# A change to a kernel

A Trainium2 kernel in raw Bass. Each change is traced through the code before it is run; then its result is given, and at the end why.

## The inputs

From the reference program:

~~~python
kernel_name = 'mk_gnn_resnorm_d1_gnn_r16_9d0d69'
_drawn_inputs = setup_inputs
def setup_inputs(seed: int=0):
    np.random.seed(seed)
    _w = jnp.asarray
    def _rec_inputs():
        import jax
        import jax.numpy as jnp
        _gk = jax.random.key(seed)
        x = -0.0003713 + 1 * jax.random.normal(jax.random.fold_in(_gk, 1), (6250, 256), jnp.float32)
        src = jax.random.randint(jax.random.fold_in(_gk, 2), (100000,), 0, 6250, jnp.int32)
        dst = jax.random.randint(jax.random.fold_in(_gk, 3), (100000,), 0, 6250, jnp.int32)
        _o = jnp.argsort(dst, stable=True)
        src = src[_o]
        dst = dst[_o]
        return (x, src, dst)
    x, src, dst = _rec_inputs()
    def _L0_gnn_setup():
        import jax, jax.numpy as jnp
        import numpy as np
        N_NODES = 3125
        def _gcn_layer(h_in, W, b, src, dst, norm_edge, n_nodes):
            h = h_in @ W
            msg = h[src] * norm_edge[:, None]
            agg = jax.ops.segment_sum(msg, dst, num_segments=n_nodes)
            return agg + b
        key = jax.random.key(seed)
        ks = jax.random.split(key, 8)
        n, c_in, c_out = (N_NODES, 256, 256)
        hid = 2 * c_out
        E = 50000
        x = jax.random.normal(ks[0], (n, c_in), dtype=jnp.float32)
        edge_index = jax.random.randint(ks[1], (2, E), 0, n, dtype=jnp.int64)
        def glorot(k, fan_in, fan_out):
            s = jnp.sqrt(6.0 / (fan_in + fan_out)).astype(jnp.float32)
            return jax.random.uniform(k, (fan_in, fan_out), jnp.float32, -s, s)
        return {'x': x, 'edge_index': edge_index, 'W1': glorot(ks[2], c_in, hid), 'b1': jnp.zeros((hid,), jnp.float32), 'W2': glorot(ks[3], hid, hid), 'b2': jnp.zeros((hid,), jnp.float32), 'W3': glorot(ks[4], hid, c_out), 'b3': jnp.zeros((c_out,), jnp.float32)}
    _L0_gnn_all = _L0_gnn_setup()
    _L0_gnn_in = {k: v for k, v in _L0_gnn_all.items() if k in ('W1', 'b1', 'W2', 'b2', 'W3', 'b3')}
    del _L0_gnn_all
    return {'x': x, 'src': src, 'dst': dst, 'L0_gnn_W1': _L0_gnn_in['W1'], 'L0_gnn_b1': _L0_gnn_in['b1'], 'L0_gnn_W2': _L0_gnn_in['W2'], 'L0_gnn_b2': _L0_gnn_in['b2'], 'L0_gnn_W3': _L0_gnn_in['W3'], 'L0_gnn_b3': _L0_gnn_in['b3']}
def setup_inputs(seed=0):
    import zlib
    import numpy as np
    out = dict(_drawn_inputs(seed))
    spreads = {'L0_gnn_b1': (0.0, 0.267), 'L0_gnn_b2': (0.0, 0.1), 'L0_gnn_b3': (0.0, 0.1)}
    factors = {'L0_gnn_W1': 8.0}
    for name, (base, spread) in spreads.items():
        noise = np.random.default_rng([zlib.crc32(name.encode()), seed]).standard_normal(out[name].shape)
        drawn = base * np.exp(spread * noise) if base else spread * noise
        out[name] = jnp.asarray(drawn.astype(out[name].dtype))
    for name, factor in factors.items():
        out[name] = (out[name] * factor).astype(out[name].dtype)
    return out
~~~

## The kernel

This version passes the check below.

~~~python
from contextlib import ExitStack
import concourse.bass as bass
from concourse import mybir
from concourse.alu_op_type import AluOpType as ALU
F32 = mybir.dt.float32
BF16 = mybir.dt.bfloat16
I32 = mybir.dt.int32
ACT = mybir.ActivationFunctionType
AX = mybir.AxisListType
P = 128
SLOTS = 18
FRONT = 9
GROUPS = [range(0, 1), range(1, 3), range(3, 6), range(6, 9), range(9, 12), range(12, 15), range(15, 18)]
SURE = 16
ORDER = [*range(0, SURE - 1), *range(SURE, SLOTS), SURE - 1]
HOT_DVE = 29
HOT_ACT = 4
HOT = HOT_DVE + HOT_ACT
BIG = 1 << 20
LN_EPS = 1e-5
def gnn_program(nc, x, src, dst, W1, b1, W2, b2, W3, b3, out):
    N, C = x.shape
    E = src.shape[0]
    HID = W1.shape[1]
    T = -(-N // P)
    LAST = N - (T - 1) * P
    CH = -(-E // P)
    RA = -(-CH // P)
    COLS = RA * P
    WHOLE = E // P
    REST = E - WHOLE * P
    SWEEP = -(-CH // SLOTS)
    KC, KH = C // P, HID // P
    WIDTH = [C, HID, C]
    HSTEPS = -(-CH // (2 * HOT))
    XG = 7
    XSTEPS = T // XG
    X_BY = [(0, 1), (0, 2), (1, 1), (0, 3), (1, 2), (0, 4), (1, 3)]
    assert len(X_BY) == XSTEPS
    assert SWEEP * SLOTS <= COLS and CH + SLOTS <= COLS and 2 * HSTEPS * HOT <= COLS
    assert XG * XSTEPS == T and 1 < REST and 0 < LAST < P
    ctx = ExitStack()
    with ctx:
        def sb(name, shape, dt=F32):
            return ctx.enter_context(nc.sbuf_tensor(name, shape, dt))
        def sem(name):
            return ctx.enter_context(nc.semaphore(name))
        table = [nc.dram_tensor(f"table{i}", (T * P, w), F32).ap() for i, w in enumerate(WIDTH)]
        raw_src = sb("raw_src", [P, RA, P], I32)
        raw_dst = sb("raw_dst", [P, RA, P], I32)
        raw_next = sb("raw_next", [P, RA, P], I32)
        srcT = sb("srcT", [P, COLS], I32)
        dstT = sb("dstT", [P, COLS], I32)
        lo = sb("lo", [P, COLS], BF16)
        hi = sb("hi", [P, COLS], BF16)
        rows = sb("rows", [P, SLOTS, HID])
        dst_f = rows[:, 0:2, :].rearrange("p a b -> p (a b)")[:, 0:COLS]
        src_f = rows[:, 2:4, :].rearrange("p a b -> p (a b)")[:, 0:COLS]
        lo_i = rows[:, 4:6, :].rearrange("p a b -> p (a b)")[:, 0:COLS].bitcast(I32)
        hi_i = rows[:, 6:8, :].rearrange("p a b -> p (a b)")[:, 0:COLS].bitcast(I32)
        steps = rows[:, 8:12, :].rearrange("p a b -> p (a b)")[:, 0:P * HOT_DVE // 2].bitcast(BF16).rearrange(
            "p (j c) -> p j c", j=P)
        viol = rows[:, 12:14, :].rearrange("p a b -> p (a b)")[:, 0:COLS]
        before = rows[:, 14, 0:(T + 1) * RA].rearrange("p (t a) -> p t a", a=RA)
        few = sb("few", [P, P], I32)
        ids = sb("ids", [P, T * P], I32)
        row_i = sb("row_i", [P, 1], I32)
        row_f = sb("row_f", [P, 1])
        ident = sb("ident", [P, P])
        ones = sb("ones", [P, P])
        zeros = sb("zeros", [P, P], BF16)
        steps_f = sb("steps_f", [P, P], BF16)
        hot_v = [sb(f"hot_v{i}", [P, P + T, HOT_DVE], BF16) for i in range(2)]
        hot_a = [sb(f"hot_a{i}", [P, HOT_ACT, P + T], BF16) for i in range(2)]
        away = sb("away", [P, 2, HOT_ACT, P + T], BF16)
        deg = sb("deg", [P, T])
        root = sb("root", [P, T])
        dinv = sb("dinv", [P, T])
        ends = sb("ends", [P, RA])
        firsts = sb("firsts", [P, T + 1])
        counts = sb("counts", [P, T + 2])
        ctl = sb("ctl", [1, T + 2])
        moved = sb("moved", [1, T])
        odd = sb("odd", [1, 2, T])
        bad = sb("bad", [1, 3])
        base_i = sb("base_i", [1, T + 1], I32)
        need_i = sb("need_i", [1, T], I32)
        slot0_i = sb("slot0_i", [1, T + 1], I32)
        general_i = sb("general_i", [1, 1], I32)
        w1 = sb("w1", [P, KC, HID])
        w2 = sb("w2", [P, KH, HID])
        w3 = sb("w3", [P, KH, C])
        b1T = sb("b1T", [P, KH])
        b2T = sb("b2T", [P, KH])
        b3b = sb("b3b", [P, C])
        eps = sb("eps", [P, 1])
        xs = sb("xs", [P, T, C])
        idx = sb("idx", [P, SLOTS], I32)
        sel = sb("sel", [P, SLOTS, P])
        acc = sb("acc", [P, HID])
        agg = sb("agg", [P, HID])
        aggT = sb("aggT", [P, HID])
        hT = sb("hT", [P, HID])
        made = sb("made", [P, HID])
        res = sb("res", [P, C])
        y1 = sb("y1", [P, C])
        y2 = sb("y2", [P, C])
        y3 = sb("y3", [P, C])
        stats = sb("stats", [P, 6])
        mv = sb("mv", [P, 2])
        sd = sb("sd", [P, 1])
        rstd = sb("rstd", [P, 1])
        ps_acc = ctx.enter_context(nc.psum_tensor("ps_acc", [P, HID], F32))
        ps_T = ctx.enter_context(nc.psum_tensor("ps_T", [P, HID], F32))
        ps_h = ctx.enter_context(nc.psum_tensor("ps_h", [P, HID], F32))
        ps_o = ctx.enter_context(nc.psum_tensor("ps_o", [P, HID], F32))
        ps_e = [ctx.enter_context(nc.psum_tensor(f"ps_e{i}", [P, 512], F32)) for i in range(2)]
        ps_d = ctx.enter_context(nc.psum_tensor("ps_d", [P, 512], F32))
        cleared = sem("cleared")
        dst_in = sem("dst_in")
        next_in = sem("next_in")
        src_in = sem("src_in")
        dst_float = sem("dst_float")
        src_float = sem("src_float")
        src_turned = sem("src_turned")
        src_kept = sem("src_kept")
        split_i = sem("split_i")
        split_done = sem("split_done")
        steps_done = sem("steps_done")
        away_done = sem("away_done")
        ones_done = sem("ones_done")
        weights_in = sem("weights_in")
        x_in = sem("x_in")
        iota_done = sem("iota_done")
        ident_done = sem("ident_done")
        dve = sem("dve")
        edge_turned = sem("edge_turned")
        edge_kept = sem("edge_kept")
        hot_made_v = sem("hot_made_v")
        hot_made_a = sem("hot_made_a")
        hot_used = sem("hot_used")
        deg_done = sem("deg_done")
        counts_done = sem("counts_done")
        counts_in = sem("counts_in")
        root_done = sem("root_done")
        control_done = sem("control_done")
        dinv_done = sem("dinv_done")
        x_scaled = [sem("x_scaled_v"), sem("x_scaled_a")]
        table0_out = sem("table0_out")
        pool_step = sem("pool_step")
        act_step = sem("act_step")
        dve_step = sem("dve_step")
        front_idx = sem("front_idx")
        back_idx = sem("back_idx")
        front_ready = sem("front_ready")
        back_ready = sem("back_ready")
        landed = [sem(f"landed{g}") for g in range(len(GROUPS))]
        opened = sem("opened")
        front_used = sem("front_used")
        window_done = sem("window_done")
        sum_taken = sem("sum_taken")
        own_in = sem("own_in")
        res_in = sem("res_in")
        acc_used = sem("acc_used")
        agg_ready = sem("agg_ready")
        turned = sem("turned")
        aggT_ready = sem("aggT_ready")
        h_done = sem("h_done")
        hT_ready = sem("hT_ready")
        o_done = sem("o_done")
        made_ready = sem("made_ready")
        made_free = sem("made_free")
        stored = sem("stored")
        y_step = sem("y_step")
        var_ready = sem("var_ready")
        sd_ready = sem("sd_ready")
        y_ready = sem("y_ready")
        y3_free = sem("y3_free")
        y_stored = sem("y_stored")
        block = ctx.enter_context(nc.Block())
        def nth(phase, t):
            return phase * T + t
        def nth_window(phase, t, per, w):
            return (phase * T + t) * per + w
        @block.sync
        def _(sp):
            def edge_loads(to, of, shift, edges_in):
                cut = [(RA - 1) * P * P + shift, WHOLE * P + shift]
                q = WHOLE - (RA - 1) * P
                sp.dma_start(to[:, 0:RA - 1, :],
                             of[shift:cut[0]].rearrange("(a q p) -> q a p", q=P, p=P)).then_inc(edges_in, 16)
                sp.dma_start(to[0:q, RA - 1, :],
                             of[cut[0]:cut[1]].rearrange("(q p) -> q p", p=P)).then_inc(edges_in, 16)
                sp.dma_start(to[q:q + 1, RA - 1, 0:REST - shift],
                             of[cut[1]:E].rearrange("(q p) -> q p", q=1)).then_inc(edges_in, 16)
            sp.sem_inc(made_free, 1)
            sp.sem_inc(y3_free, 1)
            sp.wait_ge(cleared, 1)
            edge_loads(raw_dst, dst, 0, dst_in)
            sp.wait_ge(cleared, 2)
            edge_loads(raw_src, src, 0, src_in)
            sp.wait_ge(cleared, 3)
            edge_loads(raw_next, dst, 1, next_in)
            sp.wait_ge(cleared, 4)
            for g in range(XSTEPS):
                lo_t, hi_t = g * XG, (g + 1) * XG
                n = hi_t - lo_t - (g == XSTEPS - 1)
                sp.dma_start(xs[:, lo_t:lo_t + n, :],
                             x[lo_t * P:(lo_t + n) * P, :].rearrange("(t p) c -> p t c", p=P)).then_inc(x_in, 16)
            sp.dma_start(xs[0:LAST, T - 1, :], x[(T - 1) * P:N, :]).then_inc(x_in, 16)
            for g in range(XSTEPS):
                by, nth_of = X_BY[g]
                sp.wait_ge(x_scaled[by], nth_of)
                sp.dma_start(table[0][g * XG * P:(g + 1) * XG * P, :].rearrange("(t p) c -> p t c", p=P),
                             xs[:, g * XG:(g + 1) * XG, :]).then_inc(table0_out, 16)
            def phases(per):
                for phase in range(3):
                    width = WIDTH[phase]
                    if phase == 0:
                        sp.wait_ge(table0_out, 16 * XSTEPS)
                    else:
                        sp.wait_ge(stored, 16 * T * phase)
                    def own_rows(t):
                        sp.wait_ge(acc_used, nth(phase, t) + 1)
                        sp.dma_start(acc[:, 0:width], table[phase][bass.ds(t * P, P), :]).then_inc(own_in, 16)
                    def store(t):
                        sp.wait_ge(made_ready, nth(phase, t) + 1)
                        w = WIDTH[phase + 1]
                        sp.dma_start(table[phase + 1][bass.ds(t * P, P), :], made[:, 0:w]).then_inc(stored, 16)
                        sp.wait_ge(stored, 16 * nth(phase, t) + 16)
                        sp.sem_inc(made_free, 1)
                    def residual(t, n):
                        if not isinstance(t, int) or t > 0:
                            sp.wait_ge(y_step, 2 * t - 1)
                        sp.dma_start(res[0:n, :], x[bass.ds(t * P, n), :]).then_inc(res_in, 16)
                    def result(t, n):
                        sp.wait_ge(y_ready, t + 1)
                        sp.dma_start(out[bass.ds(t * P, n), :], y3[0:n, :]).then_inc(y_stored, 16)
                        sp.wait_ge(y_stored, 16 * t + 16)
                        sp.sem_inc(y3_free, 1)
                    own_rows(0)
                    if phase < 2:
                        with sp.Fori(1, T) as t:
                            own_rows(t)
                            store(t - 1)
                        store(T - 1)
                    else:
                        residual(0, P)
                        with sp.Fori(1, T - 1) as t:
                            own_rows(t)
                            residual(t, P)
                            result(t - 1, P)
                        own_rows(T - 1)
                        residual(T - 1, LAST)
                        result(T - 2, P)
                        result(T - 1, LAST)
                sp.wait_ge(stored, 16 * 2 * T)
                sp.wait_ge(y_stored, 16 * T)
            sp.wait_ge(control_done, 1)
            general = sp.value_load(general_i[0:1, 0:1], min_val=0, max_val=1)
            with sp.If(general == 0):
                phases(1)
            with sp.Else():
                phases(SWEEP)
        @block.gpsimd
        def _(pool):
            nc.gpsimd.iota(few[:, :], pattern=[[1, P]], base=0, channel_multiplier=0).then_inc(iota_done, 1)
            nc.gpsimd.iota(row_i[:, :], pattern=[[0, 1]], base=0, channel_multiplier=1).then_inc(iota_done, 1)
            nc.gpsimd.iota(ids[:, :], pattern=[[1, T * P]], base=0, channel_multiplier=0).then_inc(iota_done, 1)
            def gather(phase, k):
                g = next(i for i, s in enumerate(GROUPS) if k in s)
                pool.indirect_dma_start(
                    out=rows[:, k, 0:WIDTH[phase]], out_offset=None, in_=table[phase][:, :],
                    in_offset=bass.IndirectOffsetOnAxis(ap=idx[:, k:k + 1], axis=0)).then_inc(landed[g], 16)
            def gather_if(need, phase, k, at_least):
                g = next(i for i, s in enumerate(GROUPS) if k in s)
                with pool.If(need >= at_least):
                    gather(phase, k)
                with pool.Else():
                    pool.inc_swdge_sem([landed[g]], [16])
            def window(phase, v, need):
                pool.wait_ge(front_idx, v + 1)
                pool.sem_inc(pool_step, 1)
                if need is None:
                    gather(phase, 0)
                else:
                    gather_if(need, phase, 0, SLOTS)
                for k in range(1, FRONT):
                    gather(phase, k)
                pool.wait_ge(back_idx, v + 1)
                pool.sem_inc(pool_step, 1)
                for k in range(FRONT, SLOTS):
                    if need is None or k < SURE:
                        gather(phase, k)
                    else:
                        gather_if(need, phase, k, k)
            def phases(per):
                for phase in range(3):
                    if phase == 0:
                        pool.wait_ge(table0_out, 16 * XSTEPS)
                    else:
                        pool.wait_ge(stored, 16 * T * phase)
                    pool.sem_inc(pool_step, 1)
                    with pool.Fori(0, T) as t:
                        if per == 1:
                            need = pool.value_load(need_i[0:1, bass.ds(t, 1)], min_val=0, max_val=99)
                            window(phase, nth_window(phase, t, per, 0), need)
                        else:
                            with pool.Fori(0, per) as w:
                                window(phase, nth_window(phase, t, per, w), None)
            pool.wait_ge(control_done, 1)
            general = pool.value_load(general_i[0:1, 0:1], min_val=0, max_val=1)
            with pool.If(general == 0):
                phases(1)
            with pool.Else():
                phases(SWEEP)
        @block.vector
        def _(v_):
            v = nc.vector
            done = [0]
            def step(ins):
                done[0] += 1
                ins.then_inc(dve, 1)
                v_.wait_ge(dve, done[0])
            v.memset(raw_dst[:, RA - 1, :], -1).then_inc(cleared, 1)
            v.memset(raw_src[:, RA - 1, :], 0).then_inc(cleared, 1)
            v.memset(raw_next[:, RA - 1, :], BIG).then_inc(cleared, 1)
            v.memset(xs[:, T - 1, :], 0.0).then_inc(cleared, 1)
            v.memset(ones[:, :], 1.0)
            v.memset(eps[:, :], LN_EPS)
            v.memset(zeros[:, :], 0.0).then_inc(ones_done, 1)
            v_.wait_ge(iota_done, 2)
            step(v.tensor_copy(row_f[:, :], row_i[:, :]))
            v.tensor_scalar(ident[:, :], few[:, :], row_f[:, 0:1], None, ALU.is_equal).then_inc(ident_done, 1)
            step(v.tensor_copy(steps_f[:, :], few[:, :]))
            v.tensor_copy(steps[:, :, :], steps_f[:, :].unsqueeze(2).broadcast_to([P, P, HOT_DVE])).then_inc(steps_done, 1)
            v_.wait_ge(dst_in, 16 * 3)
            v.tensor_copy(dst_f, raw_dst[:, :, :].rearrange("p a b -> p (a b)")).then_inc(dst_float, 1)
            for a in range(RA):
                v_.wait_ge(edge_turned, a + 1)
                v.tensor_copy(dstT[:, a * P:(a + 1) * P], ps_e[a % 2][:, 0:P]).then_inc(edge_kept, 1)
            v_.wait_ge(edge_kept, RA)
            v.tensor_scalar(lo_i, dstT[:, :], P - 1, None, ALU.bitwise_and).then_inc(split_i, 1)
            step(v.tensor_scalar(hi_i, dstT[:, :], P.bit_length() - 1, None, ALU.arith_shift_right))
            v.tensor_copy(hi[:, :], hi_i).then_inc(split_done, 1)
            v_.wait_ge(split_done, 2)
            v_.wait_ge(steps_done, 1)
            with v_.Fori(0, HSTEPS) as i:
                for b in range(2):
                    v_.wait_ge(hot_used, 2 * i + b + 1)
                    c0 = (2 * i + b) * HOT
                    v.tensor_tensor(hot_v[b][:, 0:P, :], steps[:, :, :],
                                    lo[:, bass.ds(c0, HOT_DVE)].unsqueeze(1).broadcast_to([P, P, HOT_DVE]), ALU.is_equal)
                    v.tensor_tensor(hot_v[b][:, P:P + T, :], steps[:, 0:T, :],
                                    hi[:, bass.ds(c0, HOT_DVE)].unsqueeze(1).broadcast_to([P, T, HOT_DVE]),
                                    ALU.is_equal).then_inc(hot_made_v, 1)
            v_.wait_ge(deg_done, 1)
            v.tensor_scalar(deg[:, :], ps_d[:, 0:T], 1.0, None, ALU.add).then_inc(deg_done, 1)
            v_.wait_ge(root_done, 1)
            v.reciprocal(dinv[:, :], root[:, :]).then_inc(dinv_done, 1)
            v_.wait_ge(dinv_done, 1)
            v_.wait_ge(x_in, 16 * (XSTEPS + 1))
            for g in range(XSTEPS):
                if X_BY[g][0] == 0:
                    t0 = g * XG
                    v.tensor_tensor(xs[:, t0:t0 + XG, :], xs[:, t0:t0 + XG, :],
                                    dinv[:, t0:t0 + XG].unsqueeze(2).broadcast_to([P, XG, C]),
                                    ALU.mult).then_inc(x_scaled[0], 1)
            v_.wait_ge(next_in, 16 * 3)
            v.tensor_scalar(firsts[:, :], few[:, 0:T + 1], float(P), None, ALU.mult)
            step(v.tensor_copy(ends[:, :], raw_next[:, :, P - 2]))
            step(v.tensor_tensor(before, ends[:, :].unsqueeze(1).broadcast_to([P, T + 1, RA]),
                                 firsts[:, :].unsqueeze(2).broadcast_to([P, T + 1, RA]), ALU.is_lt))
            step(v.tensor_reduce(counts[:, 0:T + 1], before, AX.X, ALU.add))
            step(v.tensor_tensor(viol, raw_dst[:, :, :].rearrange("p a b -> p (a b)"),
                                 raw_next[:, :, :].rearrange("p a b -> p (a b)"), ALU.is_gt))
            v.tensor_reduce(counts[:, T + 1:T + 2], viol, AX.X, ALU.add).then_inc(counts_in, 1)
            v_.wait_ge(counts_done, 1)
            step(v.tensor_copy(ctl[:, :], ps_T[0:1, 0:T + 2]))
            step(v.tensor_tensor(moved[:, :], ctl[:, 1:T + 1], ctl[:, 0:T], ALU.subtract))
            v.tensor_scalar(odd[:, 0, :], moved[:, :], float(FRONT), None, ALU.is_lt)
            step(v.tensor_scalar(odd[:, 1, :], moved[:, :], float(SLOTS - 1), None, ALU.is_gt))
            step(v.tensor_reduce(bad[:, 0:1], odd[:, :, :].rearrange("p a b -> p (a b)"), AX.X, ALU.add))
            step(v.tensor_tensor(bad[:, 1:2], bad[:, 0:1], ctl[:, T + 1:T + 2], ALU.add))
            step(v.tensor_scalar(bad[:, 2:3], bad[:, 1:2], 0.0, None, ALU.is_gt))
            v.tensor_copy(general_i[:, :], bad[:, 2:3])
            v.tensor_copy(base_i[:, :], ctl[:, 0:T + 1])
            v.tensor_copy(need_i[:, 1:T], moved[:, 1:T])
            v.memset(need_i[:, 0:1], 99)
            v.tensor_copy(slot0_i[:, 1:T + 1], moved[:, :])
            v.memset(slot0_i[:, 0:1], 0).then_inc(control_done, 1)
            v_.wait_ge(control_done, 1)
            v_.wait_ge(iota_done, 3)
            v_.wait_ge(src_kept, RA)
            def prepare(n, t, base, part):
                if part == 0:
                    v_.wait_ge(front_used, n + 1)
                else:
                    v_.wait_ge(opened, n + 1)
                k = part * FRONT
                v.tensor_copy(idx[:, k:k + FRONT], srcT[:, bass.ds(base + k, FRONT)]).then_inc((front_idx, back_idx)[part], 1)
                v.tensor_tensor(sel[:, k:k + FRONT, :],
                                ids[:, bass.ds(t * P, P)].unsqueeze(1).broadcast_to([P, FRONT, P]),
                                dstT[:, bass.ds(base + k, FRONT)].unsqueeze(2).broadcast_to([P, FRONT, P]),
                                ALU.is_equal).then_inc((front_ready, back_ready)[part], 1)
            def take_sum(phase, n, tile, first):
                v_.wait_ge(window_done, n + 1)
                if first:
                    v_.wait_ge(own_in, 16 * (tile + 1))
                w = WIDTH[phase]
                v.tensor_tensor(acc[:, 0:w], ps_acc[:, 0:w], acc[:, 0:w], ALU.add).then_inc(sum_taken, 1)
            def finish(t, taken):
                v_.wait_ge(sum_taken, taken)
                v.scalar_tensor_tensor(y1[:, :], acc[:, 0:C], dinv[:, bass.ds(t, 1)], b3b[:, :], ALU.mult, ALU.add).then_inc(acc_used, 1)
                v_.wait_ge(acc_used, nth(2, t) + 2)
                v_.wait_ge(res_in, 16 * (t + 1))
                v.scalar_tensor_tensor(y2[:, :], y1[:, :], 0.0, res[:, :], ALU.max, ALU.add).then_inc(y_step, 1)
                v_.wait_ge(y_step, 2 * t + 1)
                v.bn_stats(stats[:, :], y2[:, :]).then_inc(y_step, 1)
                v_.wait_ge(y_step, 2 * t + 2)
                v_.sem_inc(dve_step, 1)
                v.bn_aggr(mv[:, :], stats[:, :]).then_inc(var_ready, 1)
                v_.wait_ge(sd_ready, t + 1)
                v.reciprocal(rstd[:, :], sd[:, :]).then_inc(var_ready, 1)
                v_.wait_ge(var_ready, 2 * t + 2)
                v_.wait_ge(y3_free, t + 1)
                v.tensor_scalar(y3[:, :], y2[:, :], mv[:, 0:1], rstd[:, 0:1], ALU.subtract, ALU.mult).then_inc(y_ready, 1)
            def base_of(t):
                return v_.value_load(base_i[0:1, bass.ds(t, 1)], min_val=0, max_val=CH - 1)
            def one_window():
                for phase in range(3):
                    base = base_of(0)
                    prepare(nth(phase, 0), 0, base, 0)
                    prepare(nth(phase, 0), 0, base, 1)
                    with v_.Fori(1, T) as t:
                        n = nth(phase, t)
                        base = base_of(t)
                        prepare(n, t, base, 0)
                        take_sum(phase, n - 1, n - 1, True)
                        prepare(n, t, base, 1)
                        if phase == 2:
                            finish(t - 1, n + 1)
                    n = nth(phase, T)
                    take_sum(phase, n - 1, n - 1, True)
                    if phase == 2:
                        finish(T - 1, n + 1)
            def sweeps():
                for phase in range(3):
                    with v_.Fori(0, T) as t:
                        tile = nth(phase, t)
                        def one(w, first):
                            n = nth_window(phase, t, SWEEP, w)
                            prepare(n, t, w * SLOTS, 0)
                            prepare(n, t, w * SLOTS, 1)
                            v_.wait_ge(sum_taken, n + 1)
                            take_sum(phase, n, tile, first)
                        one(0, True)
                        with v_.Fori(1, SWEEP) as w:
                            one(w, False)
                        if phase == 2:
                            finish(t, (tile + 1) * SWEEP + 1)
            general = v_.value_load(general_i[0:1, 0:1], min_val=0, max_val=1)
            with v_.If(general == 0):
                one_window()
            with v_.Else():
                sweeps()
        @block.scalar
        def _(act):
            act.wait_ge(src_in, 16 * 3)
            nc.scalar.activation(src_f, raw_src[:, :, :].rearrange("p a b -> p (a b)"), ACT.Copy).then_inc(src_float, 1)
            act.wait_ge(split_i, 1)
            nc.scalar.activation(lo[:, :], lo_i, ACT.Copy).then_inc(split_done, 1)
            act.wait_ge(next_in, 16 * 3)
            act.dma_start(w1[:, :, :], W1.rearrange("(k p) n -> p k n", p=P)).then_inc(weights_in, 16)
            act.dma_start(w2[:, :, :], W2.rearrange("(k p) n -> p k n", p=P)).then_inc(weights_in, 16)
            act.dma_start(w3[:, :, :], W3.rearrange("(k p) n -> p k n", p=P)).then_inc(weights_in, 16)
            act.dma_start(b3b[:, :], b3.rearrange("(a c) -> a c", a=1).broadcast_to([P, C])).then_inc(weights_in, 16)
            with nc.allow_non_contiguous_dma(reason="two bias vectors, one value to a partition"):
                act.dma_start(b1T[:, :], b1.rearrange("(m p) -> p m", p=P)).then_inc(weights_in, 16)
                act.dma_start(b2T[:, :], b2.rearrange("(m p) -> p m", p=P)).then_inc(weights_in, 16)
            act.wait_ge(split_done, 2)
            act.wait_ge(steps_done, 1)
            with act.Fori(0, HSTEPS) as i:
                for b in range(2):
                    act.wait_ge(hot_used, 2 * i + b + 1)
                    act.sem_inc(act_step, 1)
                    c0 = (2 * i + b) * HOT + HOT_DVE
                    for c in range(HOT_ACT):
                        nc.scalar.activation(away[:, b, c, 0:P], steps_f[:, :], ACT.Abs, bias=lo[:, bass.ds(c0 + c, 1)], scale=-1.0)
                        last = nc.scalar.activation(away[:, b, c, P:P + T], steps_f[:, 0:T], ACT.Abs,
                                                    bias=hi[:, bass.ds(c0 + c, 1)], scale=-1.0)
                    last.then_inc(away_done, 1)
                    act.wait_ge(away_done, 2 * i + b + 1)
                    nc.scalar.activation(hot_a[b][:, :, :], away[:, b, :, :], ACT.Relu, bias=ones[:, 0:1],
                                         scale=-1.0).then_inc(hot_made_a, 1)
            act.wait_ge(deg_done, 2)
            nc.scalar.activation(root[:, :], deg[:, :], ACT.Sqrt).then_inc(root_done, 1)
            act.wait_ge(dinv_done, 1)
            act.wait_ge(x_in, 16 * (XSTEPS + 1))
            for g in range(XSTEPS):
                if X_BY[g][0] == 1:
                    for t in range(g * XG, (g + 1) * XG):
                        ins = nc.scalar.activation(xs[:, t, :], xs[:, t, :], ACT.Copy, scale=dinv[:, t:t + 1])
                    ins.then_inc(x_scaled[1], 1)
            for a in range(RA):
                act.wait_ge(src_turned, a + 1)
                nc.scalar.activation(srcT[:, a * P:(a + 1) * P], ps_e[a % 2][:, 0:P], ACT.Copy).then_inc(src_kept, 1)
            act.sem_inc(acc_used, 1)
            act.wait_ge(weights_in, 16 * 6)
            def scale(phase, t, per):
                n = nth(phase, t)
                w = WIDTH[phase]
                act.wait_ge(sum_taken, (n + 1) * per + 1)
                act.sem_inc(act_step, 1)
                nc.scalar.activation(agg[:, 0:w], acc[:, 0:w], ACT.Copy, scale=dinv[:, bass.ds(t, 1)]).then_inc(agg_ready, 1)
                act.wait_ge(agg_ready, n + 1)
                act.sem_inc(acc_used, 1)
            def relu_T(ps, bias, n, sem_, at):
                for m in range(KH):
                    ins = nc.scalar.activation(hT[:, m * P:(m + 1) * P], ps[:, m * P:(m + 1) * P], ACT.Relu,
                                               bias=bias[:, m:m + 1])
                ins.then_inc(hT_ready, 1)
            def tile(phase, t, per):
                n = nth(phase, t)
                scale(phase, t, per)
                act.wait_ge(turned, n + 1)
                if phase == 0:
                    nc.scalar.activation(aggT[:, 0:C], ps_T[:, 0:C], ACT.Copy).then_inc(aggT_ready, 1)
                    act.wait_ge(h_done, t + 1)
                    relu_T(ps_h, b1T, n, h_done, t)
                else:
                    relu_T(ps_T, b2T, n, turned, n)
                w = WIDTH[phase + 1]
                act.wait_ge(o_done, n + 1)
                act.wait_ge(made_free, n + 1)
                act.sem_inc(act_step, 1)
                nc.scalar.activation(made[:, 0:w], ps_o[:, 0:w], ACT.Copy, scale=dinv[:, bass.ds(t, 1)]).then_inc(made_ready, 1)
            def deviation(t):
                act.wait_ge(var_ready, 2 * t + 1)
                nc.scalar.activation(sd[:, :], mv[:, 1:2], ACT.Sqrt, bias=eps[:, 0:1]).then_inc(sd_ready, 1)
            def phases(per):
                for phase in range(2):
                    with act.Fori(0, T) as t:
                        tile(phase, t, per)
                with act.Fori(0, T) as t:
                    deviation(t)
            act.wait_ge(control_done, 1)
            general = act.value_load(general_i[0:1, 0:1], min_val=0, max_val=1)
            with act.If(general == 0):
                phases(1)
            with act.Else():
                phases(SWEEP)
        @block.tensor
        def _(pe):
            mm = nc.tensor.matmul
            pe.sem_inc(hot_used, 2)
            pe.sem_inc(front_used, 1)
            pe.sem_inc(sum_taken, 1)
            pe.wait_ge(ident_done, 1)
            def turn_edges(of, floated, turned_, kept):
                pe.wait_ge(floated, 1)
                for a in range(RA):
                    if a >= 2:
                        pe.wait_ge(kept, a - 1)
                    nc.tensor.transpose(ps_e[a % 2][:, 0:P], of[:, a * P:(a + 1) * P], ident[:, :]).then_inc(turned_, 1)
            turn_edges(dst_f, dst_float, edge_turned, edge_kept)
            pe.wait_ge(ones_done, 1)
            mm(ps_d[:, 0:T], zeros[:, :], zeros[:, 0:T], start=True, stop=False, skip_group_check=True)
            with pe.Fori(0, HSTEPS) as i:
                for b in range(2):
                    n = 2 * i + b + 1
                    def add(place, tile):
                        return mm(ps_d[:, 0:T], place, tile, start=False, stop=False, skip_group_check=True)
                    pe.wait_ge(hot_made_v, n)
                    for c in range(HOT_DVE):
                        add(hot_v[b][:, 0:P, c], hot_v[b][:, P:P + T, c])
                    pe.wait_ge(hot_made_a, n)
                    for c in range(HOT_ACT):
                        last = add(hot_a[b][:, c, 0:P], hot_a[b][:, c, P:P + T])
                    last.then_inc(hot_used, 1)
            mm(ps_d[:, 0:T], zeros[:, :], zeros[:, 0:T], start=False, stop=True, skip_group_check=True).then_inc(deg_done, 1)
            pe.wait_ge(edge_kept, RA)
            turn_edges(src_f, src_float, src_turned, src_kept)
            pe.wait_ge(counts_in, 1)
            mm(ps_T[:, 0:T + 2], ones[:, :], counts[:, :], start=True, stop=True).then_inc(counts_done, 1)
            pe.wait_ge(control_done, 1)
            pe.wait_ge(weights_in, 16 * 6)
            def slots(phase, n, ks, first, need=None):
                w = WIDTH[phase]
                for k in ks:
                    for g, s in enumerate(GROUPS):
                        if k == next(o for o in ORDER if o in s):
                            pe.wait_ge(landed[g], 16 * len(s) * (n + 1))
                    if k == 0:
                        pe.wait_ge(front_ready, n + 1)
                        pe.wait_ge(sum_taken, n + 1)
                    if k == FRONT:
                        pe.wait_ge(back_ready, n + 1)
                    if need is not None and k >= SURE:
                        with pe.If(need >= k):
                            mm(ps_acc[:, 0:w], sel[:, k, :], rows[:, k, 0:w], start=False, stop=False)
                        continue
                    ins = mm(ps_acc[:, 0:w], sel[:, k, :], first if k == 0 else rows[:, k, 0:w],
                             start=(k == 0), stop=(k == ORDER[-1]))
                    if k == 0:
                        ins.then_inc(opened, 1)
                    if k == FRONT - 1:
                        ins.then_inc(front_used, 1)
                    if k == ORDER[-1]:
                        ins.then_inc(window_done, 1)
            def turn(phase, t):
                n = nth(phase, t)
                pe.wait_ge(agg_ready, n + 1)
                for m in range(WIDTH[phase] // P):
                    ins = nc.tensor.transpose(ps_T[:, m * P:(m + 1) * P], agg[:, m * P:(m + 1) * P], ident[:, :])
                ins.then_inc(turned, 1)
            def hidden(t):
                pe.wait_ge(aggT_ready, t + 1)
                for m in range(KH):
                    for k in range(KC):
                        ins = mm(ps_h[:, m * P:(m + 1) * P], w1[:, k, m * P:(m + 1) * P], aggT[:, k * P:(k + 1) * P],
                                 start=(k == 0), stop=(k == KC - 1))
                ins.then_inc(h_done, 1)
            def product(phase, t):
                n = nth(phase, t)
                w = WIDTH[phase + 1]
                wt = w2 if phase == 0 else w3
                pe.wait_ge(hT_ready, n + 1)
                for m in range(KH):
                    ins = mm(ps_o[:, 0:w], hT[:, m * P:(m + 1) * P], wt[:, m, :], start=(m == 0), stop=(m == KH - 1))
                ins.then_inc(o_done, 1)
            def one_window():
                for phase in range(3):
                    def first_rows(t):
                        at = pe.value_load(slot0_i[0:1, bass.ds(t, 1)], min_val=0, max_val=SLOTS - 1)
                        return rows[:, bass.ds(at, 1), 0:WIDTH[phase]].rearrange("p a w -> p (a w)")
                    slots(phase, nth(phase, 0), ORDER, rows[:, 0, 0:WIDTH[phase]])
                    with pe.Fori(1, T) as t:
                        n = nth(phase, t)
                        slots(phase, n, ORDER[0:5], first_rows(t))
                        if phase < 2:
                            turn(phase, t - 1)
                        slots(phase, n, ORDER[5:9], None)
                        if phase == 0:
                            hidden(t - 1)
                        need = pe.value_load(need_i[0:1, bass.ds(t, 1)], min_val=0, max_val=99)
                        slots(phase, n, ORDER[9:13], None)
                        if phase == 0:
                            product(phase, t - 1)
                        slots(phase, n, ORDER[13:], None, need)
                        if phase == 1:
                            product(phase, t - 1)
                    if phase < 2:
                        turn(phase, T - 1)
                        if phase == 0:
                            hidden(T - 1)
                        product(phase, T - 1)
            def sweeps():
                for phase in range(3):
                    with pe.Fori(0, T) as t:
                        with pe.Fori(0, SWEEP) as w:
                            slots(phase, nth_window(phase, t, SWEEP, w), ORDER, rows[:, 0, 0:WIDTH[phase]])
                        if phase < 2:
                            turn(phase, t)
                            if phase == 0:
                                hidden(t)
                            product(phase, t)
            general = pe.value_load(general_i[0:1, 0:1], min_val=0, max_val=1)
            with pe.If(general == 0):
                one_window()
            with pe.Else():
                sweeps()
_INS = ['x', 'src', 'dst', 'L0_gnn_W1', 'L0_gnn_b1', 'L0_gnn_W2', 'L0_gnn_b2', 'L0_gnn_W3', 'L0_gnn_b3']
def kernel(**inputs):
    import numpy as _np
    import concourse.bacc as _bacc
    from concourse import mybir as _mybir
    from concourse.bass_utils import run_bass_kernel_spmd as _run
    nc = _bacc.Bacc("TRN2", target_bir_lowering=False, num_devices=1)
    arrays, args = {}, []
    for name in _INS:
        a = _np.ascontiguousarray(inputs[name])
        arrays[f"in_{name}_dram"] = a
        args.append(nc.dram_tensor(f"in_{name}_dram", a.shape, _mybir.dt.from_np(a.dtype), kind="ExternalInput").ap())
    out = nc.dram_tensor("out_0_dram", inputs["x"].shape, _mybir.dt.float32, kind="ExternalOutput").ap()
    gnn_program(nc, *args, out)
    r = _run(nc, [arrays], core_ids=[0])
    return r.results[0]["out_0_dram"]
~~~

## The check

Each version is built for the chip and then run in the instruction-level simulator with its race detector on. The run must end, and the outputs must be finite and agree with the reference within bounds. A version can fail by a data race, a semaphore race, a deadlock, NaN or inf, wrong values, a read of memory that it has not written, or a refusal by the build. The simulator fills memory that was never written with NaN and refuses most reads of bytes that still belong to an earlier tile.

## Change 1, to the kernel above

~~~diff
--- before.py
+++ after.py
@@ -515,21 +515,22 @@
                 nc.scalar.activation(agg[:, 0:w], acc[:, 0:w], ACT.Copy, scale=dinv[:, bass.ds(t, 1)]).then_inc(agg_ready, 1)
                 act.wait_ge(agg_ready, n + 1)
                 act.sem_inc(acc_used, 1)
-            def relu_T(ps, bias, n, sem_, at):
-                for m in range(KH):
-                    ins = nc.scalar.activation(hT[:, m * P:(m + 1) * P], ps[:, m * P:(m + 1) * P], ACT.Relu,
-                                               bias=bias[:, m:m + 1])
-                ins.then_inc(hT_ready, 1)
+            def relu_T(ps, bias, m):
+                nc.scalar.activation(hT[:, m * P:(m + 1) * P], ps[:, m * P:(m + 1) * P], ACT.Relu,
+                                     bias=bias[:, m:m + 1]).then_inc(hT_ready, 1)
             def tile(phase, t, per):
                 n = nth(phase, t)
                 scale(phase, t, per)
-                act.wait_ge(turned, n + 1)
                 if phase == 0:
+                    act.wait_ge(turned, n + 1)
                     nc.scalar.activation(aggT[:, 0:C], ps_T[:, 0:C], ACT.Copy).then_inc(aggT_ready, 1)
-                    act.wait_ge(h_done, t + 1)
-                    relu_T(ps_h, b1T, n, h_done, t)
+                    for m in range(KH):
+                        act.wait_ge(h_done, KH * t + m + 1)
+                        relu_T(ps_h, b1T, m)
                 else:
-                    relu_T(ps_T, b2T, n, turned, n)
+                    act.wait_ge(turned, n + 1)
+                    for m in range(KH):
+                        relu_T(ps_T, b2T, m)
                 w = WIDTH[phase + 1]
                 act.wait_ge(o_done, n + 1)
                 act.wait_ge(made_free, n + 1)
@@ -620,13 +621,13 @@
                     for k in range(KC):
                         ins = mm(ps_h[:, m * P:(m + 1) * P], w1[:, k, m * P:(m + 1) * P], aggT[:, k * P:(k + 1) * P],
                                  start=(k == 0), stop=(k == KC - 1))
-                ins.then_inc(h_done, 1)
+                    ins.then_inc(h_done, 1)
             def product(phase, t):
                 n = nth(phase, t)
                 w = WIDTH[phase + 1]
                 wt = w2 if phase == 0 else w3
-                pe.wait_ge(hT_ready, n + 1)
                 for m in range(KH):
+                    pe.wait_ge(hT_ready, KH * n + m + 1)
                     ins = mm(ps_o[:, 0:w], hT[:, m * P:(m + 1) * P], wt[:, m, :], start=(m == 0), stop=(m == KH - 1))
                 ins.then_inc(o_done, 1)
             def one_window():
@@ -644,10 +645,10 @@
                         if phase == 0:
                             hidden(t - 1)
                         need = pe.value_load(need_i[0:1, bass.ds(t, 1)], min_val=0, max_val=99)
-                        slots(phase, n, ORDER[9:13], None)
+                        slots(phase, n, ORDER[9:12], None)
                         if phase == 0:
                             product(phase, t - 1)
-                        slots(phase, n, ORDER[13:], None, need)
+                        slots(phase, n, ORDER[12:], None, need)
                         if phase == 1:
                             product(phase, t - 1)
                     if phase < 2:
~~~

### Trace

1. The diff, hunk by hunk.
 - `relu_T(ps, bias, m)`: one 128-column activation into `hT`, with `hT_ready` +1 per block (was +1 per tile).
 - `tile`: phase 0 waits `h_done` at `KH * t + m + 1` before each block read of `ps_h`; phase 1 waits `turned` once, then runs four blocks from `ps_T`.
 - `hidden`: `ins.then_inc(h_done, 1)` moves inside the `m` loop.
 - `product`: `hT_ready` is awaited per block at `KH * n + m + 1`; `ps_o` is written as before.
 - `one_window`: the slot split becomes `ORDER[9:12]` and `ORDER[12:]`.
 No buffer is added. The PSUM tensors are `ps_acc`, `ps_T`, `ps_h`, `ps_o`, two `ps_e` and `ps_d`, each [128, 512] fp32, 2 KiB per partition: seven banks out of eight.

2. Semaphore totals. HID = 512, so KH = 4; C = 256, so KC = 2; N = 6250, so T = 49.
 `h_done`, phase 0 only: tile 0 takes it to 1, 2, 3, 4; ACT waits for 1, 2, 3, 4. Tile 24 has waits 97..100 and tile 48 has 193..196, and PE ends at 196.
 `hT_ready`, phases 0 and 1: n = 0 gives 1..4; n = 48 gives 193..196; phase 1 starts at n = 49 with 197..200; n = 97 gives 389..392. PE waits for `KH * n + m + 1`, the same values.
 Each semaphore has one incrementing engine, and the increments sit on FIFO activations or on matmuls. The Trainium skill's tensor-engine page says that matmuls start and complete in program order. No other increment can meet a wait. The arithmetic closes.

3. Does the slot split lose or repeat a slot? `ORDER` is 0..14, 16, 17, 15. `ORDER[9:12]` is 9, 10, 11; `ORDER[12:]` is 12, 13, 14, 16, 17, 15. Each appears once. The waits on `landed` fall at k = 9, at k = 12 (group 12..14), and at k = 16, since 16 is the first of group 15..17 in `ORDER`. `back_ready` is still awaited at k = 9. `need` is loaded before and only consulted for k >= 16. `stop` and `window_done` remain on k = 15. This closes.

4. Can the earlier `product` deadlock? In phase 0 it now runs after slot 11. It needs `hT_ready`, which needs `h_done`, which PE has raised in `hidden(t - 1)` after slot 8. ACT reaches the relus after `aggT_ready`, before its waits on `o_done` and `made_free`. ACT in turn waits for `sum_taken` of window n - 1, taken by DVE on a `window_done` already past. Nothing needs slot 12 of the current window first. This closes.

5. Is `hT` overwritten while PE reads it? `relu_T` for tile n + 1 follows `act.wait_ge(o_done, n + 1)` of tile n, and `o_done` is on the last of that tile's four products. Within a tile, PE reads columns 0:128 while ACT may write 128:256 and later: disjoint SBUF bytes, and each read waits for its own block. This closes.

6. Are `ps_h`, `ps_T` and `ps_o` reused across tiles too early? `hidden(t)` follows `product(0, t - 1)` on PE, whose last wait is for `KH * (t - 1) + 4`, so all four reads of `ps_h` by tile t - 1 are complete. In phase 1, `turn(t)` follows `product(1, t - 1)`, which waits for the last relu on `ps_T`. For `ps_o`, block 0 of tile n waits for a relu that ACT runs after the `made` activation of tile n - 1, a FIFO engine. Across tiles these close.

7. Within one tile, do PE and ACT touch `ps_h` together? The lines on PE are now:
 `ins = mm(ps_h[:, m * P:(m + 1) * P], ...)` then `ins.then_inc(h_done, 1)` for each m.
 On ACT: `act.wait_ge(h_done, KH * t + m + 1)` then the Relu of `ps[:, m * P:(m + 1) * P]`.
 For t = 0: PE runs m = 0, k = 0 and k = 1, and `h_done` becomes 1. PE goes straight on with m = 1 into columns 128:256, with no wait anywhere in the `m` loop. ACT is released at 1 and reads columns 0:128.
 The bytes of the two accesses differ: bytes 0..511 against 512..1023 per partition. But `ps_h` is 512 fp32 columns, 2048 bytes, exactly one bank, and both accesses span all 128 partitions, so all four quadrants.

8. Does disjointness of columns suffice? The Trainium skill's PSUM page says no: a TensorE write and a ScalarE read in one bank and quadrant at the same time raise `PSUM_COLLISION`, disjoint columns included, and colliding reads mostly return wrong data; hardware does not arbitrate. Ordering is needed per bank and quadrant. Before the change, ACT waited for the last of eight matmuls, so no PE write to `ps_h` was outstanding. Now six matmuls remain after `h_done` = 1, four after 2, two after 3.

9. Could another wait separate them? PE's next wait is at the slots of `ORDER[9:12]`, after the whole `hidden` loop; the wait on `hT_ready` is in `product`, later still. ACT has only the `h_done` waits. So the read of block 0 is unordered against the writes of blocks 1 to 3, block 1 against 2 and 3, and block 2 against 3. In time the overlap is near too: the six remaining matmuls are queued with no wait between them when ACT is released. The clash exists in every phase 0 tile, in both branches of the control `If`. This is a fault.

10. The has_written bits: does `start=(k == 0)` of m = 1 spoil block 0? It clears the bank's bits, not its data, and block 0's group of two matmuls is finished by then. The values in columns 0:128 stay. No wrong sum arises from this.

11. Do the other per-block paths have the same clash? Phase 1 waits for `turned`, on the last of four transposes, and PE then writes `ps_acc` and `ps_o`, not `ps_T`. ACT reads `ps_o` only after `o_done`, on the last product. These close.

12. Weighing. Counts, slot order, SBUF reuse and liveness all hold, and no operand shape becomes illegal. One fault remains: the ACT read of a `ps_h` block beside PE writes in the same bank, with nothing ordering them, first met in tile 0 of phase 0. Byte ranges are disjoint, so values could come out right in a model that looked only at bytes; the bank conflict is what a race check would report. The forecast is a PSUM bank conflict between PE and ACT on `ps_h`.

Verdict before the run: it fails with a data race (chance of passing: 8 in 100).

### Result

The version failed with a data race.

~~~text
PsumBankConflict: PSUM bank conflict (core 0): Activation READ(ps_h) and the earlier PE WRITE(ps_h) both use PSUM bank 2, partitions 0-31, and nothing orders them: the earlier instruction is PE instruction #846 and engine Activation is only synchronized with PE instructions through #840.
Prior Instruction I-2180 :  PE Matmult out=[dt.float32@ps_h_set+384:[[512, 128], [1, 128]]] in=[dt.float32@aggT_set+128:[[512, 128], [1, 128]], dt.float32@w1_set+896:[[1024, 128], [1, 128]]] start_tensor_calc=False stop_tensor_calc=True tile_size=(128, 128) tile_position=(0, 0)  update:S[h_done]++1
Current Instruction I-1809 : ACT Activation wait:S[h_done]>=R[Activation_tmp_1806] out=[dt.float32@hT_set:[[512, 128], [1, 128]]] in=[dt.float32@ps_h_set:[[512, 128], [1, 128]], dt.float32@b1T_set:[[4, 128], [1, 1]], 1, 0] func=ActivationFunctionType.Relu  update:S[hT_ready]++1
~~~

## Trying a fix

Steps 7 to 9 found it: the ACT Relu reads block 0 at `ps_h_set`, while the PE Matmult writes block 3 at `ps_h_set+384`, same bank 2. PE #846 against #840 leaves the six matmuls counted there. Per-block overlap needs four banks; `ps_e` and `ps_d` are idle by then.

~~~diff
--- before.py
+++ after.py
@@ -117,4 +117,5 @@
         ps_e = [ctx.enter_context(nc.psum_tensor(f"ps_e{i}", [P, 512], F32)) for i in range(2)]
         ps_d = ctx.enter_context(nc.psum_tensor("ps_d", [P, 512], F32))
+        h_banks = [ps_h, ps_e[0], ps_e[1], ps_d]
         cleared = sem("cleared")
         dst_in = sem("dst_in")
@@ -527,5 +528,5 @@
                     for m in range(KH):
                         act.wait_ge(h_done, KH * t + m + 1)
-                        relu_T(ps_h, b1T, m)
+                        relu_T(h_banks[m], b1T, m)
                 else:
                     act.wait_ge(turned, n + 1)
@@ -620,5 +621,5 @@
                 for m in range(KH):
                     for k in range(KC):
-                        ins = mm(ps_h[:, m * P:(m + 1) * P], w1[:, k, m * P:(m + 1) * P], aggT[:, k * P:(k + 1) * P],
+                        ins = mm(h_banks[m][:, m * P:(m + 1) * P], w1[:, k, m * P:(m + 1) * P], aggT[:, k * P:(k + 1) * P],
                                  start=(k == 0), stop=(k == KC - 1))
                     ins.then_inc(h_done, 1)
~~~

Each of the KH = 4 blocks gets its own bank, so PE's later blocks never meet ACT's read. Seven banks stay allocated. The risk is the reuse of setup banks: `edge_kept` covers DVE's `ps_e` reads, `aggT_ready` follows ACT's `srcT` copies, and `control_done` follows DVE's `ps_d` read. Across tiles, `product` awaits all four relus before the next `hidden`. No count changes, and `start=(k == 0)` clears old bits, so a pass is likely. Chance of passing: 92 in 100.

The patched version passed the check.

The run bears out the cure: with one bank per block, the check finds no conflict, though the patched version was not run on a chip. The patch cures the fault and keeps both the per-block hand-over and the moved `product`. It gives up no overlap, but `ps_e` and `ps_d` are no longer free after setup, and `h_banks` holds just four entries with no assertion on `KH`. The try's "Per-block overlap needs four banks" holds only while `hidden` runs its four blocks without a wait. Two banks used in turn, with a wait on `hT_ready` before a bank is written again, would also order the accesses and leave PE one block ahead of ACT.

## Why change 1 failed

The rule that decides the case is in the Trainium skill's PSUM page and in the message: two engines need order per bank and quadrant, so disjoint columns do not help. Before the change, `h_done` rose only on the last of the eight matmuls, and that protected every Relu read of `ps_h`. A chip would be harmed where the accesses overlap, by `PSUM_COLLISION` and mostly wrong reads; that was not run.

The trace in hindsight. Steps 7 to 9 decided it, and the run agrees with their finding.

Step 9 is too broad in "PE's next wait is at the slots of `ORDER[9:12]`". That holds in the `Fori(1, T)` loop; after `hidden(T - 1)`, and in `sweeps`, `product` follows at once and the next wait is on `hT_ready`. The finding stands, since that wait too comes after all eight matmuls.

Step 2 is wrong in "No other increment can meet a wait". PE can raise `h_done` to 2, 3 or 4 while ACT still waits for 1, and ACT can do the same with `hT_ready` while PE waits. This is safe because each such increment is ordered after the increments that the wait counts.

The counts in step 2 (196 and 392) and the slot split in step 3 recount correctly. The patched version keeps both, and the check reports no fault in them. No second fault was named.

To carry over. When a completion signal is moved from the end of a group of matmuls to each block, check whether the blocks share a PSUM bank and quadrant: a ScalarE or VectorE access to a finished block still needs order against the later TensorE writes to that bank and quadrant, even at disjoint columns.
